# A change to a kernel

A Trainium2 kernel in Tile. Each change is traced through the code before it is run; then its result is given, and at the end why.

## The inputs

The reference program's inputs, by name, type and shape:

~~~text
x: float32 [2, 512, 512]
ctx_512: float32 [2, 1024, 128]
L0_xattn_Wq: float32 [2048, 512]
L0_xattn_w_kc_q: float32 [16, 128, 384]
L0_xattn_w_kc_kv: float32 [16, 128, 128]
L0_xattn_W_qr: float32 [16, 384, 64]
L0_xattn_W_kr: float32 [16, 128, 64]
L0_xattn_Wo: float32 [512, 2048]
L0_ffn_gate_w: float32 [2048, 512]
L0_ffn_gate_b: float32 [2048]
L0_ffn_val_w: float32 [2048, 512]
L0_ffn_val_b: float32 [2048]
L0_ffn_out_w: float32 [512, 2048]
L0_ffn_out_b: float32 [512]
~~~

## The kernel

This version passes the check below.

~~~python
from contextlib import ExitStack
import numpy as np
import concourse.bacc as bacc
import concourse.bass as bass
import concourse.tile as tile
from concourse import bass_isa, mybir
from concourse._compat import with_exitstack
from concourse.bass_utils import run_bass_kernel_spmd
from concourse.masks import make_identity
F32 = mybir.dt.float32
F32R = mybir.dt.float32r
F16 = mybir.dt.float16
BF16 = mybir.dt.bfloat16
I32 = mybir.dt.int32
AF = mybir.ActivationFunctionType
ALU = mybir.AluOpType
AX = mybir.AxisListType
B, S, L, DIM = 2, 512, 1024, 512
H, K, DC, DCQ, R = 16, 128, 128, 384, 64
HID = 4 * DIM
NT = B * S // 128
P = 128
WA = 4 * K + DCQ
WALL = WA + 3 * R + DC + DIM
MAGIC = 12582912.0
ATT = 2.0 ** 15
def sb(t):
    return t.bitcast(F32)
@with_exitstack
def cross_attention_ffn(ctx: ExitStack, tc, x, ctxt, wall, wkr, tq, tk, fw, fbias, out):
    nc = tc.nc
    pool = lambda name, bufs, **kw: ctx.enter_context(tc.tile_pool(name=name, bufs=bufs, **kw))
    const = pool("const", 1)
    big = pool("big", 1)
    psc = pool("psc", 2, space=bass.MemoryType.PSUM)
    psa = pool("psa", 2, space=bass.MemoryType.PSUM)
    psb = pool("psb", 2, space=bass.MemoryType.PSUM)
    dram = pool("dram", 1, space=bass.MemoryType.DRAM)
    small = pool("small", 4)
    def bank(p, name):
        return p.tile([P, 512], F32, tag=p.name, name=name)
    ident = const.tile([P, P], F32, name="ident")
    make_identity(nc, ident)
    ones = const.tile([P, P], F32, name="ones")
    nc.gpsimd.memset(ones, 1.0)
    x1 = const.tile([P, NT, DIM], F32, name="x1")
    kvh = const.tile([P, B, L // P, DC], F16, name="kvh")
    kvl = const.tile([P, B, L // P, DC], F16, name="kvl")
    inv = const.tile([P, 1], F32, name="inv")
    kd = [dram.tile([P, 2, B * L], F32, name=f"kd{p}") for p in range(H // 2)]
    fd = [dram.tile([P, 4 * HID], BF16, name=f"fd{n}") for n in range(3)]
    fg = const.tile([P, 3, 2], F32, name="fg")
    def rstd_of(var, n, name):
        v = small.tile([P, n], F32, name=f"v_{name}", tag=f"v{n}")
        nc.vector.tensor_scalar(v, var, 1e-5, None, ALU.add)
        s = small.tile([P, n], F32, name=f"s_{name}", tag=f"s{n}")
        nc.scalar.activation(s, v, AF.Sqrt)
        y = small.tile([P, n], F32, name=f"y_{name}", tag=f"y{n}")
        nc.vector.reciprocal(y, s)
        t = small.tile([P, n], F32, name=f"t_{name}", tag=f"t{n}")
        nc.vector.tensor_tensor(t, y, y, ALU.mult)
        nc.vector.tensor_tensor(t, t, v, ALU.mult)
        nc.vector.tensor_scalar(t, t, -0.5, 1.5, ALU.mult, ALU.add)
        nc.vector.tensor_tensor(y, y, t, ALU.mult)
        return y
    def stats(src, mv, name):
        st = small.tile([P, 6], F32, name=f"bn_{name}", tag="bn")
        nc.vector.bn_stats(st, src)
        nc.vector.bn_aggr(mv, st)
    att = ExitStack()
    apool = lambda name, bufs: att.enter_context(tc.tile_pool(name=name, bufs=bufs))
    tab = apool("tab", 1)
    wraw = apool("wraw", 1)
    wspl = apool("wspl", 2)
    wobp = apool("wobp", 1)
    wop = apool("wop", 3)
    raw_of, w_of, wo_of = {}, {}, {}
    def load_raw(h):
        raw = wraw.tile([P, WALL], F32, tag="raw", name=f"raw{h}")
        nc.sync.dma_start(raw, wall[h])
        raw_of[h] = raw
    def split_a(h):
        raw = raw_of[h]
        whi = wspl.tile([P, WA], F32R, tag="whi", name=f"whi{h}")
        wlo = wspl.tile([P, WA], F32R, tag="wlo", name=f"wlo{h}")
        wr = wspl.tile([P, 3, 2 * R], F32R, tag="wr", name=f"wr{h}")
        w_of[h] = (whi, wlo, wr)
        nc.gpsimd.tensor_scalar(whi, raw[:, 0:WA], 1.0, 0.0, ALU.mult, ALU.add)
        nc.gpsimd.tensor_tensor(wlo, raw[:, 0:WA], sb(whi), ALU.subtract)
        rq = raw[:, WA:WA + 3 * R].rearrange("p (c r) -> p c r", c=3)
        nc.scalar.copy(wr[:, :, 0:R], rq)
        nc.gpsimd.tensor_tensor(wr[:, :, R:2 * R], rq, sb(wr[:, :, 0:R]), ALU.subtract)
    def split_b(h):
        raw = raw_of.pop(h)
        bh = wobp.tile([P, DC + DIM], F32R, tag="bh", name=f"bh{h}")
        bl = wobp.tile([P, DC + DIM], F32R, tag="bl", name=f"bl{h}")
        rb = raw[:, WA + 3 * R:]
        nc.scalar.copy(bh, rb)
        nc.gpsimd.tensor_tensor(bl, rb, sb(bh), ALU.subtract)
        ps = bank(psb, f"wops{h}")
        for n, (a, c) in enumerate(((bh, bh), (bh, bl), (bl, bh))):
            nc.tensor.matmul(ps, lhsT=a[:, 0:DC], rhs=c[:, DC:], start=n == 0, stop=n == 2)
        woh = wop.tile([P, DIM], F32R, tag="woh", name=f"woh{h}")
        wol = wop.tile([P, DIM], F32R, tag="wol", name=f"wol{h}")
        nc.scalar.activation(woh, ps, AF.Copy, scale=inv)
        nc.vector.scalar_tensor_tensor(wol, ps, inv, sb(woh), ALU.mult, ALU.subtract)
        wo_of[h] = (woh, wol)
    cosq = tab.tile([P, 3, S], F32, name="cosq")
    sinq = tab.tile([P, 3, S], F32, name="sinq")
    hidh = big.tile([P, 4, B * S], F32R, tag="hidh", name="hidh")
    hidl = big.tile([P, 4, B * S], F32R, tag="hidl", name="hidl")
    with tc.tile_pool(name="set1", bufs=1) as s1, tc.tile_pool(name="set3", bufs=3) as s3:
        cs = s1.tile([P, B * L], F32, name="cs")
        cw = s1.tile([P, B * L], F32, name="cw")
        ck = s1.tile([P, 2, L], F32, name="ck")
        kvt = s1.tile([P, B * L], F32, name="kvt")
        khi = s1.tile([P, B * L], F32R, name="khi")
        klo = s1.tile([P, B * L], F32R, name="klo")
        wk = s1.tile([P, H * R], F32, name="wk")
        wkh = s1.tile([P, H * R], F32R, name="wkh")
        wkl = s1.tile([P, H * R], F32R, name="wkl")
        for q in range(2):
            cols = slice(q * L, (q + 1) * L)
            nc.sync.dma_start(ck[:, q, :], tk[:, q, :])
            nc.sync.dma_start(cs[:, cols], ctxt[:, cols])
            nc.scalar.dma_start(cw[0:64, cols], ctxt[64:128, cols])
            nc.scalar.dma_start(cw[64:128, cols], ctxt[0:64, cols])
        nc.sync.dma_start(wk, wkr)
        for t in range(0, NT, 2):
            nc.sync.dma_start(x1[:, t:t + 2, :], x[t * P:(t + 2) * P, :].rearrange("(t p) c -> p t c", p=P))
        load_raw(0)
        nc.scalar.dma_start(cosq, tq[:, 0])
        nc.scalar.dma_start(sinq, tq[:, 1])
        nc.scalar.copy(wkh, wk)
        nc.gpsimd.tensor_tensor(wkl, wk, sb(wkh), ALU.subtract)
        for q in range(4):
            cols = slice(q * 512, (q + 1) * 512)
            tcol = slice((q % 2) * 512, (q % 2) * 512 + 512)
            nc.vector.tensor_tensor(kvt[:, cols], cs[:, cols], ck[:, 0, tcol], ALU.mult)
            nc.gpsimd.tensor_tensor(cw[:, cols], cw[:, cols], ck[:, 1, tcol], ALU.mult)
            nc.vector.tensor_tensor(kvt[:, cols], kvt[:, cols], cw[:, cols], ALU.add)
            nc.scalar.copy(khi[:, cols], kvt[:, cols])
            nc.vector.tensor_tensor(klo[:, cols], kvt[:, cols], sb(khi[:, cols]), ALU.subtract)
        mv = const.tile([P, NT, 2], F32, name="mv")
        for t in range(NT):
            stats(x1[:, t, :], mv[:, t, :], f"ln1_{t}")
        rs = rstd_of(mv[:, :, 1], NT, "ln1")
        for t in range(NT):
            hid = s3.tile([P, DIM], F32, tag="hid", name=f"hid{t}")
            nc.vector.tensor_scalar(hid, x1[:, t, :], mv[:, t, 0:1], rs[:, t:t + 1], ALU.subtract, ALU.mult)
            ps = bank(psb, f"hidps{t}")
            for c in range(4):
                nc.tensor.transpose(ps[:, c * P:(c + 1) * P], hid[:, c * P:(c + 1) * P], ident)
            pv = ps.rearrange("p (c s) -> p c s", c=4)
            cols = slice(t * P, (t + 1) * P)
            nc.scalar.copy(hidh[:, :, cols], pv)
            nc.vector.tensor_tensor(hidl[:, :, cols], pv, sb(hidh[:, :, cols]), ALU.subtract)
        am = small.tile([P, 1], F32, name="am", bufs=1)
        nc.vector.tensor_reduce(am, kvt, AX.X, ALU.max, apply_absolute_value=True)
        ama = small.tile([P, 1], F32, name="ama", bufs=1)
        nc.gpsimd.partition_all_reduce(ama, am, P, bass_isa.ReduceOp.max)
        nc.vector.tensor_scalar(ama, ama, 1e-30, None, ALU.max)
        p2 = small.tile([P, 1], F32, name="p2", bufs=1)
        nc.vector.tensor_scalar(p2.bitcast(I32), ama.bitcast(I32), 0x7F800000, None, ALU.bitwise_and)
        kscale = small.tile([P, 1], F32, name="kscale", bufs=1)
        nc.vector.tensor_scalar(inv, p2, 2.0 ** -14, None, ALU.mult)
        nc.vector.reciprocal(kscale, inv)
        nc.vector.tensor_scalar(inv, inv, 1.0 / ATT, None, ALU.mult)
        for q in range(4):
            ps = bank(psb, f"kvps{q}")
            for c in range(4):
                o = q * 512 + c * P
                nc.tensor.transpose(ps[:, c * P:(c + 1) * P], kvt[:, o:o + P], ident)
            dst = slice((q % 2) * 4, (q % 2) * 4 + 4)
            pv = ps.rearrange("p (c d) -> p c d", c=4)
            nc.scalar.activation(kvh[:, q // 2, dst, :], pv, AF.Copy, scale=kscale)
            nc.vector.scalar_tensor_tensor(kvl[:, q // 2, dst, :], pv, kscale, kvh[:, q // 2, dst, :], ALU.mult, ALU.subtract)
        for p in range(H // 2):
            for q in range(4):
                cols = slice(q * 512, (q + 1) * 512)
                ps = bank(psa, f"kps{p}_{q}")
                wc = slice(p * P, (p + 1) * P)
                for n, (a, c) in enumerate(((wkh, khi), (wkh, klo), (wkl, khi))):
                    nc.tensor.matmul(ps, lhsT=a[:, wc], rhs=c[:, cols], start=n == 0, stop=n == 2)
                k2 = s3.tile([P, 2, 512], F32R, tag="k2", name=f"k2_{p}_{q}")
                nc.scalar.copy(k2[:, 0, :], ps)
                nc.vector.tensor_tensor(k2[:, 1, :], ps, sb(k2[:, 0, :]), ALU.subtract)
                nc.sync.dma_start(kd[p][:, :, cols], sb(k2))
        split_a(0)
        split_b(0)
    qk = apool("qk", 1)
    cp = apool("cp", 2)
    up = apool("up", 2)
    lp = apool("lp", 3)
    hp = apool("hp", 3)
    t1p = apool("t1p", 2)
    ttp = apool("ttp", 1)
    kst = apool("kst", 2)
    ep = apool("ep", 2)
    etp = apool("etp", 3)
    cst = apool("cst", 4)
    fwp = apool("fwp", 2)
    fbp = apool("fbp", 1)
    NI = B * H
    t1_of, ks_of, et_of, c_of, q_of, rope_of = {}, {}, {}, {}, {}, {}
    def load_keys(i):
        h, b = i // B, i % B
        src = kd[h // 2]
        r = (h % 2) * 64
        cols = slice(b * L, (b + 1) * L)
        ks = kst.tile([P, L], F32R, tag="ks", name=f"ks{i}")
        nc.sync.dma_start(sb(ks[0:64, :]), src[r:r + 64, 0, cols])
        nc.sync.dma_start(sb(ks[64:128, :]), src[r:r + 64, 1, cols])
        ks_of[i] = ks
    def q_down(i):
        h, b = i // B, i % B
        whi, wlo, _ = w_of[h]
        cols = slice(b * S, (b + 1) * S)
        ps = bank(psa, f"qps{i}")
        n = 0
        for c in range(4):
            wc = slice(c * K, (c + 1) * K)
            for a, m in ((whi, hidh), (whi, hidl), (wlo, hidh)):
                nc.tensor.matmul(ps, lhsT=a[:, wc], rhs=m[:, c, cols], start=n == 0, stop=n == 11)
                n += 1
        qh = qk.tile([P, S], F32R, tag="qh", name=f"qh{i}")
        ql = qk.tile([P, S], F32R, tag="ql", name=f"ql{i}")
        nc.scalar.copy(qh, ps)
        nc.vector.tensor_tensor(ql, ps, sb(qh), ALU.subtract)
        q_of[i] = (qh, ql)
    def q_up(i):
        h = i // B
        whi, wlo, _ = w_of[h]
        qh, ql = q_of.pop(i)
        us, cs, hs = {}, {}, []
        def rotate(j):
            u, c = us.pop(j), cs.pop(j)
            nc.gpsimd.tensor_tensor(c, c, sinq[:, j, :], ALU.mult)
            nc.gpsimd.tensor_tensor(u, u, c, ALU.add)
            hi = hp.tile([P, S], F32R, tag="h", name=f"h{i}_{j}")
            lo = lp.tile([P, S], F32R, tag="l", name=f"l{i}_{j}")
            nc.scalar.copy(hi, u)
            nc.gpsimd.tensor_tensor(lo, u, sb(hi), ALU.subtract)
            hs.append((j, hi, lo))
        for j in range(3):
            ps = bank(psa, f"bps{i}_{j}")
            wc = slice(4 * K + j * P, 4 * K + (j + 1) * P)
            for n, (a, m) in enumerate(((whi, qh), (whi, ql), (wlo, qh))):
                nc.tensor.matmul(ps, lhsT=a[:, wc], rhs=m, start=n == 0, stop=n == 2)
            cc = cp.tile([P, S], F32, tag="c", name=f"c{i}_{j}")
            if j < 2:
                nc.scalar.copy(cc, ps)
                cs[1 - j] = cc
            else:
                nc.scalar.copy(cc[0:64, :], ps[64:128, :])
                nc.scalar.copy(cc[64:128, :], ps[0:64, :])
                cs[2] = cc
            u = up.tile([P, S], F32, tag="u", name=f"u{i}_{j}")
            nc.vector.tensor_tensor(u, ps, cosq[:, j, :], ALU.mult)
            us[j] = u
            if j == 1:
                rotate(1)
                rotate(0)
        rotate(2)
        rope_of[i] = hs
    def q_rank(i):
        h = i // B
        wr = w_of[h][2]
        ps = bank(psa, f"rps{i}")
        n = 0
        for j, hi, lo in rope_of.pop(i):
            for m in (hi, lo):
                nc.tensor.matmul(ps, lhsT=wr[:, j, :], rhs=m, start=n == 0, stop=n == 5)
                n += 1
        t1 = t1p.tile([P, S], F32R, tag="t1", name=f"t1_{i}")
        t2 = t1p.tile([64, S], F32R, tag="t2", name=f"t2_{i}")
        t = ttp.tile([P, S], F32, tag="t", name=f"tt_{i}")
        nc.scalar.copy(t1[0:64, :], ps[0:64, :])
        nc.scalar.copy(t1[64:128, :], ps[0:64, :])
        nc.vector.tensor_tensor(t[64:128, :], ps[0:64, :], sb(t1[0:64, :]), ALU.subtract)
        nc.vector.tensor_tensor(t2, t[64:128, :], ps[64:128, :], ALU.add)
        t1_of[i] = (t1, t2)
    def attend(i, st):
        t1, t2 = t1_of[i]
        ks = ks_of[i]
        if st % 2 == 0:
            et_of[i, st // 2] = etp.tile([P, 2, L // P, 2 * P], F16, tag="et", name=f"et{i}_{st}")
        et = et_of[i, st // 2]
        rows = slice(st * P, (st + 1) * P)
        half = slice((st % 2) * P, (st % 2) * P + P)
        ps = psc.tile([P, L], F32, tag="sc", name=f"sc{i}_{st}")
        for n in range(2):
            nc.tensor.matmul(ps[:, n * 512:(n + 1) * 512], lhsT=t1[:, rows], rhs=ks[:, n * 512:(n + 1) * 512], start=True, stop=False)
        for n in range(2):
            nc.tensor.matmul(ps[:, n * 512:(n + 1) * 512], lhsT=t2[:, rows], rhs=ks[0:64, n * 512:(n + 1) * 512], start=False, stop=True)
        m = small.tile([P, 3], F32, tag="m", name=f"m{i}_{st}")
        nc.vector.tensor_reduce(m[:, 0:1], ps, AX.X, ALU.max, negate=True)
        nc.scalar.activation(ps, ps, AF.Exp, bias=m[:, 0:1], accum_out=m[:, 1:2])
        nc.vector.tensor_scalar(m[:, 2:3], m[:, 1:2], 1.0 / ATT, None, ALU.mult)
        nc.vector.reciprocal(m[:, 2:3], m[:, 2:3])
        e = ep.tile([P, 2, L], F16, tag="e", name=f"e{i}_{st}")
        nc.scalar.activation(e[:, 0, :], ps, AF.Copy, scale=m[:, 2:3])
        nc.vector.scalar_tensor_tensor(e[:, 1, :], ps, m[:, 2:3], e[:, 0, :], ALU.mult, ALU.subtract)
        nc.sync.dma_start_transpose(et.rearrange("p a c s -> p (a c) s")[:, :, half], e.rearrange("p a l -> p (a l)"))
    cps = {}
    def mix(i, part):
        b = i % B
        et = et_of.pop((i, part))
        if part == 0:
            cps[i] = bank(psb, f"cps{i}")
        ps = cps[i]
        cols = slice(part * 2 * P, (part + 1) * 2 * P)
        for c in range(8):
            for n, (a, m) in enumerate(((kvh, 0), (kvh, 1), (kvl, 0))):
                nc.tensor.matmul(ps[:, cols], lhsT=a[:, b, c, :], rhs=et[:, m, c, :], start=c == 0 and n == 0, stop=c == 7 and n == 2)
        if part == 1:
            ch = cst.tile([P, S], F32R, tag="ch", name=f"ch{i}")
            cl = cst.tile([P, S], F32R, tag="cl", name=f"cl{i}")
            nc.scalar.copy(ch, ps)
            nc.vector.tensor_tensor(cl, ps, sb(ch), ALU.subtract)
            c_of[i] = (ch, cl)
            cps.pop(i)
    def project(pair, b, st):
        ps = bank(psb, f"ops{pair}_{b}_{st}")
        rows = slice(st * P, (st + 1) * P)
        n = 0
        for h in (2 * pair, 2 * pair + 1):
            ch, cl = c_of[h * B + b]
            woh, wol = wo_of[h]
            for a, w in ((ch, woh), (ch, wol), (cl, woh)):
                nc.tensor.matmul(ps, lhsT=a[:, rows], rhs=w, start=n == 0, stop=n == 5)
                n += 1
        t = b * 4 + st
        nc.vector.tensor_tensor(x1[:, t, :], ps, x1[:, t, :], ALU.add)
    NP = 16
    FP = 4 * HID // NP
    fsum = {}
    def weight_sum(n, p):
        if p == 0:
            fsum[n] = small.tile([P, NP], F32, tag="fsum", name=f"fsum{n}", bufs=2)
        w = fwp.tile([P, FP], F32, tag="fw", name=f"fs{n}_{p}")
        nc.sync.dma_start(w, fw[n][:, p * FP:(p + 1) * FP])
        nc.scalar.activation(w, w, AF.Abs, accum_out=fsum[n][:, p:p + 1])
        if p == NP - 1:
            tot = small.tile([P, 1], F32, tag="ftot", name=f"ftot{n}", bufs=2)
            nc.vector.tensor_reduce(tot, fsum[n], AX.X, ALU.add)
            ps = bank(psb, f"fps{n}")
            nc.tensor.matmul(ps[:, 0:1], lhsT=ones, rhs=tot, start=True, stop=True)
            g = small.tile([P, 2], F32, tag="fgs", name=f"fgs{n}", bufs=2)
            nc.vector.tensor_scalar(g[:, 0:1], ps[:, 0:1], 1.0 / (4 * HID * P), 1e-5, ALU.mult, ALU.max)
            nc.vector.tensor_scalar(fg[:, n, 0:1], g[:, 0:1], 1.0 / 127.0, None, ALU.mult)
            nc.vector.tensor_scalar(g[:, 1:2], g[:, 0:1], -0.5, None, ALU.mult)
            nc.vector.tensor_scalar(g[:, 0:1], g[:, 0:1], 0.5, None, ALU.mult)
            fsum[n] = g
    def weight_tern(n, p):
        g = fsum[n]
        w = fwp.tile([P, FP], F32, tag="fw", name=f"ft{n}_{p}")
        nc.sync.dma_start(w, fw[n][:, p * FP:(p + 1) * FP])
        lt = fbp.tile([P, FP], BF16, tag="lt", name=f"lt{n}_{p}")
        nc.vector.tensor_scalar(lt, w, g[:, 1:2], None, ALU.is_lt)
        nc.vector.scalar_tensor_tensor(lt, w, g[:, 0:1], lt, ALU.is_gt, ALU.subtract)
        nc.sync.dma_start(fd[n][:, p * FP:(p + 1) * FP], lt)
    fill = []
    for n in range(3):
        fill += [lambda n=n, p=p: weight_sum(n, p) for p in range(NP)]
        fill += [lambda n=n, p=p: weight_tern(n, p) for p in range(NP)]
    load_keys(0)
    load_raw(1)
    q_down(0)
    q_up(0)
    q_rank(0)
    todo = []
    for i in range(NI + 1):
        h, b = i // B, i % B
        if i < NI:
            attend(i, 0)
            if i + 1 < NI:
                load_keys(i + 1)
                q_down(i + 1)
            attend(i, 1)
            if i + 1 < NI:
                q_up(i + 1)
        if i:
            mix(i - 1, 0)
        if i < NI:
            attend(i, 2)
        if i:
            mix(i - 1, 1)
        if i < NI:
            attend(i, 3)
            if i + 1 < NI:
                q_rank(i + 1)
        if i and ((i - 1) // B) % 2:
            todo += [(((i - 1) // B) // 2, (i - 1) % B, st) for st in range(4)]
        for _ in range(2 if i < NI - 1 else len(todo)):
            if todo:
                project(*todo.pop(0))
        if i < NI and b == 0 and h + 1 < H:
            split_a(h + 1)
            split_b(h + 1)
            if h + 2 < H:
                load_raw(h + 2)
        for _ in range(3):
            if fill:
                fill.pop(0)()
    assert not todo and not fill
    att.close()
    ff = pool("ff", 1)
    f2 = pool("f2", 2)
    wgv = [big.tile([P, 4, HID], BF16, tag=t, name=f"w{t}") for t in ("hidh", "hidl")]
    for n in range(2):
        nc.sync.dma_start(wgv[n], fd[n].rearrange("p (c f) -> p c f", c=4))
    wout = ff.tile([P, 16, DIM], BF16, name="wout")
    nc.sync.dma_start(wout, fd[2].rearrange("p (c f) -> p c f", c=16))
    bias = ff.tile([P, 2 * HID + DIM], F32, name="bias")
    nc.scalar.dma_start(bias, fbias.to_broadcast((P, 2 * HID + DIM)))
    def quantize(src, n, name):
        am = small.tile([P, 1], F32, tag="qam", name=f"am_{name}")
        nc.vector.tensor_reduce(am, src, AX.X, ALU.max, apply_absolute_value=True)
        nc.vector.tensor_scalar(am, am, 1e-5, None, ALU.max)
        sc = small.tile([P, 1], F32, tag="qsc", name=f"sc_{name}")
        nc.vector.reciprocal(sc, am)
        nc.vector.tensor_scalar(sc, sc, 127.0, None, ALU.mult)
        nc.vector.tensor_scalar(src, src, sc, MAGIC, ALU.mult, ALU.add)
        q = f2.tile([P, n], BF16, tag=f"q{n}", name=f"q_{name}")
        nc.vector.tensor_scalar(q, src, MAGIC, None, ALU.subtract)
        qt = f2.tile([P, n // P, P], BF16, tag=f"qt{n}", name=f"qt_{name}")
        nc.sync.dma_start_transpose(qt, q)
        return am, qt
    def ff_in(t):
        mv = small.tile([P, 2], F32, tag="mv2", name=f"mv2_{t}")
        stats(x1[:, t, :], mv, f"ln2_{t}")
        rs = rstd_of(mv[:, 1:2], 1, f"ln2_{t}")
        y = f2.tile([P, DIM], F32, tag="y", name=f"y{t}")
        nc.vector.tensor_scalar(y, x1[:, t, :], mv[:, 0:1], rs, ALU.subtract, ALU.mult)
        am, qt = quantize(y, DIM, f"in{t}")
        sc = small.tile([P, 2], F32, tag="sc2", name=f"sc2_{t}")
        for n in range(2):
            nc.vector.tensor_tensor(sc[:, n:n + 1], am, fg[:, n, 0:1], ALU.mult)
        nc.gpsimd.tensor_tensor(x1[:, t, :], x1[:, t, :], bias[:, 2 * HID:], ALU.add)
        return qt, sc
    def ff_hidden(t, qt, sc):
        hd = f2.tile([P, HID], F32, tag="hd", name=f"hd{t}")
        for j in range(4):
            cols = slice(j * 512, (j + 1) * 512)
            ps = psc.tile([P, 2, 512], F32, tag="sc", name=f"gv{t}_{j}")
            for n in range(2):
                for c in range(4):
                    nc.tensor.matmul(ps[:, n, :], lhsT=qt[:, c, :], rhs=wgv[n][:, c, cols], start=c == 0, stop=c == 3)
            g = f2.tile([P, 512], F32, tag="g", name=f"g{t}_{j}")
            v = f2.tile([P, 512], F32, tag="v", name=f"vv{t}_{j}")
            nc.vector.scalar_tensor_tensor(g, ps[:, 0, :], sc[:, 0:1], bias[:, cols], ALU.mult, ALU.add)
            nc.scalar.activation(g, g, AF.Silu)
            nc.vector.scalar_tensor_tensor(v, ps[:, 1, :], sc[:, 1:2], bias[:, HID + j * 512:HID + (j + 1) * 512], ALU.mult, ALU.add)
            nc.gpsimd.tensor_tensor(hd[:, cols], g, v, ALU.mult)
        return quantize(hd, HID, f"h{t}")
    def ff_out(t, am, qt):
        ps = bank(psb, f"fo{t}")
        for c in range(16):
            nc.tensor.matmul(ps, lhsT=qt[:, c, :], rhs=wout[:, c, :], start=c == 0, stop=c == 15)
        sc = small.tile([P, 1], F32, tag="sc3", name=f"sc3_{t}")
        nc.vector.tensor_tensor(sc, am, fg[:, 2, 0:1], ALU.mult)
        o = f2.tile([P, DIM], F32, tag="of", name=f"of{t}")
        nc.vector.scalar_tensor_tensor(o, ps, sc, x1[:, t, :], ALU.mult, ALU.add)
        nc.sync.dma_start(out[t * P:(t + 1) * P, :], o)
    nxt = ff_in(0)
    pend = None
    for t in range(NT):
        cur = nxt
        if t + 1 < NT:
            nxt = ff_in(t + 1)
        hq = ff_hidden(t, *cur)
        if pend is not None:
            ff_out(*pend)
        pend = (t, *hq)
    ff_out(*pend)
def _table(length, dim):
    e = np.arange(0, dim, 2, dtype=np.float32) / np.float32(dim)
    inv = np.float32(1.0) / np.power(10000.0, e.astype(np.float64)).astype(np.float32)
    f = (np.arange(length, dtype=np.float32)[:, None] * inv[None, :]).astype(np.float32).astype(np.float64)
    sgn = np.where(np.arange(dim) < dim // 2, -1.0, 1.0)[:, None]
    cos = np.repeat(np.cos(f), 2, axis=-1).T
    sin = np.repeat(np.sin(f), 2, axis=-1).T * sgn
    return cos.astype(np.float32), sin.astype(np.float32)
def kernel(**inp):
    a = {k: np.asarray(v) for k, v in inp.items()}
    x = np.ascontiguousarray(a["x"]).reshape(B * S, DIM)
    ctxt = np.ascontiguousarray(a["ctx_512"].reshape(B * L, DC).T)
    perm = np.concatenate([np.arange(0, 128), np.arange(192, 320), np.arange(128, 192), np.arange(320, 384)])
    wq = a["L0_xattn_Wq"].reshape(H, K, 4, P).transpose(0, 3, 2, 1).reshape(H, P, 4 * K)
    wu = a["L0_xattn_w_kc_q"][:, :, perm]
    wr = a["L0_xattn_W_qr"][:, perm, :].reshape(H, 3, P, R).transpose(0, 2, 1, 3).reshape(H, P, 3 * R)
    wv = a["L0_xattn_w_kc_kv"]
    wo = a["L0_xattn_Wo"].T.reshape(H, K, DIM)
    wall = np.ascontiguousarray(np.concatenate([wq, wu, wr, wv, wo], axis=2))
    wkr = np.ascontiguousarray(a["L0_xattn_W_kr"].transpose(1, 0, 2).reshape(DC, H * R))
    cq, sq = _table(S, DCQ)
    tq = np.stack([t[perm].reshape(3, P, S).transpose(1, 0, 2) for t in (cq, sq)], axis=1)
    tk = np.stack(_table(L, DC), axis=1)
    fw = [
        a[n].T.reshape(-1, P, a[n].shape[0]).transpose(1, 0, 2).reshape(P, 4 * HID)
        for n in ("L0_ffn_gate_w", "L0_ffn_val_w", "L0_ffn_out_w")
    ]
    fbias = np.concatenate([a["L0_ffn_gate_b"], a["L0_ffn_val_b"], a["L0_ffn_out_b"]])[None, :]
    arrays = {"x": x, "ctxt": ctxt, "wall": wall, "wkr": wkr, "tq": tq, "tk": tk, "fg": fw[0], "fv": fw[1], "fo": fw[2], "fb": fbias}
    arrays = {k: np.ascontiguousarray(v) for k, v in arrays.items()}
    nc = bacc.Bacc("TRN2", target_bir_lowering=False, num_devices=1)
    d = {k: nc.dram_tensor(f"in_{k}", v.shape, mybir.dt.from_np(v.dtype), kind="ExternalInput").ap() for k, v in arrays.items()}
    out = nc.dram_tensor("out", (B * S, DIM), F32, kind="ExternalOutput").ap()
    with tile.TileContext(nc) as tc:
        cross_attention_ffn(tc, d["x"], d["ctxt"], d["wall"], d["wkr"], d["tq"], d["tk"], [d["fg"], d["fv"], d["fo"]], d["fb"], out)
    r = run_bass_kernel_spmd(nc, [{f"in_{k}": v for k, v in arrays.items()}], core_ids=[0])
    return r.results[0]["out"].reshape(B, S, DIM)
~~~

## The check

Each version is built for the chip and then run in the instruction-level simulator with its race detector on. The run must end, and the outputs must be finite and agree with the reference within bounds. A version can fail by a data race, a semaphore race, a deadlock, NaN or inf, wrong values, a read of memory that it has not written, or a refusal by the build. The simulator fills memory that was never written with NaN and refuses most reads of bytes that still belong to an earlier tile. Tile gives a tile its slot at its first write; tiles of one tag take their slots in the order in which the code first writes them, while other ready work may be reordered; a deadlock over slots is found when the kernel is built.

## Change 1, to the kernel above

~~~diff
--- before.py
+++ after.py
@@ -364,11 +364,20 @@
     for n in range(3):
         fill += [lambda n=n, p=p: weight_sum(n, p) for p in range(NP)]
         fill += [lambda n=n, p=p: weight_tern(n, p) for p in range(NP)]
+    def weights(h):
+        if h < H:
+            split_a(h)
+            split_b(h)
+            if h + 1 < H:
+                load_raw(h + 1)
+    load_raw(1)
     load_keys(0)
-    load_raw(1)
     q_down(0)
     q_up(0)
     q_rank(0)
+    weights(1)
+    q_down(1)
+    q_up(1)
     todo = []
     for i in range(NI + 1):
         h, b = i // B, i % B
@@ -376,10 +385,12 @@
             attend(i, 0)
             if i + 1 < NI:
                 load_keys(i + 1)
-                q_down(i + 1)
+                q_rank(i + 1)
+            if i + 2 < NI:
+                q_down(i + 2)
             attend(i, 1)
-            if i + 1 < NI:
-                q_up(i + 1)
+            if i + 2 < NI:
+                q_up(i + 2)
         if i:
             mix(i - 1, 0)
         if i < NI:
@@ -388,18 +399,13 @@
             mix(i - 1, 1)
         if i < NI:
             attend(i, 3)
-            if i + 1 < NI:
-                q_rank(i + 1)
         if i and ((i - 1) // B) % 2:
             todo += [(((i - 1) // B) // 2, (i - 1) % B, st) for st in range(4)]
         for _ in range(2 if i < NI - 1 else len(todo)):
             if todo:
                 project(*todo.pop(0))
-        if i < NI and b == 0 and h + 1 < H:
-            split_a(h + 1)
-            split_b(h + 1)
-            if h + 2 < H:
-                load_raw(h + 2)
+        if i < NI and b == 1:
+            weights(h + 2)
         for _ in range(3):
             if fill:
                 fill.pop(0)()
~~~

### Trace

1. The diff, hunk by hunk.
- Hunk 1: adds `weights(h)` (`split_a`, `split_b`, then `load_raw(h + 1)`); moves `load_raw(1)` first; the prologue gains `weights(1)`, `q_down(1)`, `q_up(1)`. Tags: raw (1 slot), whi/wlo/wr (2), bh/bl (1), woh/wol (3), qh/ql (1), h/l (3), c/u (2), psa, psb.
- Hunk 2: in trip i, `q_rank(i + 1)` follows `attend(i, 0)`; `q_down` and `q_up` run for i+2. Tags: t1/t2 (2), t (1), qh/ql, h/l, c/u, psa.
- Hunk 3: removes the late `q_rank`; weights are split at `b == 1` for head h+2, where before it was `b == 0` for head h+1.
No pool size, shape or operand type changes.

2. Do the dictionary lookups succeed? `raw_of[1]` comes from `load_raw(1)`; `weights(1)` pops it and loads raw2. `weights(h + 2)` at trip 1 uses raw2 and loads raw3; at trip 27 (h=13) `weights(15)` uses raw15, loaded at trip 25. At trips 29 and 31, `if h < H` is false. `q_down(i + 2)` needs head i//2+1: trip 0 needs head 1 (prologue), trip 2 needs head 2 (end of trip 1), trip 29 needs head 15 (trip 27). `q_rank(i + 1)` pops `rope_of[i + 1]`, set by `q_up` in trip i-1 or the prologue. Every key exists.

3. Do h and l (`hp = apool("hp", 3)`, `lp = apool("lp", 3)`) fit? Each `q_up` writes three of each, and only `q_rank` reads them. Prologue: `q_up(0)`, `q_rank(0)`, `q_up(1)`. Trip i: `q_rank(i + 1)` stands before `q_up(i + 2)`. The three slots are read before they are wanted again. `qh`/`ql` are read by the `q_up` that follows each `q_down`, so one slot suffices.

4. Do t1/t2 (`t1p = apool("t1p", 2)`) fit? In trip i, `t1_i` is read by `attend(i, 0..3)` and `t1_{i+1}` is written after `attend(i, 0)`. Its slot is that of `t1_{i-1}`, last read by `attend(i - 1, 3)`. Two live tiles, two slots.

5. Do whi/wlo/wr (`wspl = apool("wspl", 2)`) fit? `split_a(h + 2)` at the end of trip 2h+1 needs the slot of head h. `whi{h}` is last read by `q_up(2h + 1)` in trip 2h-1 (the prologue for h=0), `wr{h}` by `q_rank(2h + 1)` in trip 2h. Both precede the split in the code.

6. woh/wol: `wop = apool("wop", 3)`. The only readers are the matmuls of `project`, `for h in (2 * pair, 2 * pair + 1)`, so pair 0 holds `woh0` and `woh1` until its last call. The `todo` list by hand, appended when `((i - 1) // B) % 2` is 1, two popped per trip:
- trip 1 end: `weights(2)` writes `woh2`; three slots now hold heads 0, 1, 2.
- trip 3: (3-1)//2 = 1, adds (0,0,0..3), issues (0,0,0), (0,0,1). Then `b == 1`, h=1: `weights(3)` writes `woh3`.
- trip 4: adds (0,1,0..3), issues (0,0,2), (0,0,3).
- trip 5: issues (0,1,0), (0,1,1); then `weights(4)` writes `woh4`.
- trip 6: issues (0,1,2), (0,1,3), the last reads of `woh0` and `woh1`.
`woh3` is a fourth live tile: its write, `nc.scalar.activation(woh, ps, AF.Copy, scale=inv)`, waits for the release of `woh0` or `woh1`, which needs `project(0, 1, 3)` of trip 6. In the passing code `split_b(3)` stood at the end of trip 4, also ahead of trips 5 and 6, and `split_b(4)` at the end of trip 6. A late release is therefore survivable through reordering, and the question is whether anything those projects need depends on `woh3`.

7. What do the projects need? Each takes `bank(psb, f"ops{pair}_{b}_{st}")`, and `bank` uses `tag=p.name`, so `wops`, `cps`, `fps` and `ops` tiles share the two slots of `psb = pool("psb", 2, ...)` and are first written in code order. `wops3` is read by the write of `woh3` and `wol3`, so it keeps one slot until `woh3` is written. The psb tiles after it have one slot among them.

8. The passing code on that one slot. After `wops3` (end of trip 4) come `cps4`, `ops0_1_0`, `ops0_1_1`, `cps5`, `ops0_1_2`, `ops0_1_3`, with `fps0` among them, and only then `wops4`. Each drains alone: `cps` into ch/cl (four slots; `ch4` takes the slot of `ch0`, released by (0,0,3) in trip 4), `ops` into `x1`. `ops0_1_3` precedes `wops4`, so `woh0` and `woh1` are freed, and both `woh3` and `woh4` find slots.

9. The changed code on that one slot. psb order from the end of trip 3: `wops3`; trip 4 `cps3`, `ops0_0_2`, `ops0_0_3`; trip 5 `cps4`, `ops0_1_0`, `ops0_1_1`, `wops4`; trip 6 `cps5`, `ops0_1_2`, `ops0_1_3`. The fills: three per trip, `weight_sum(0, 15)` is fill 15, trip 5, so `fps0` comes after `wops4`. The tiles up to `ops0_1_1` pass through the free slot. Can `wops4` be written? It needs `bh4`/`bl4`; the single bh/bl slot is released by the matmuls into `wops3`, which finish without `woh3`, and raw4 loads once raw3's readers end. `split_a(4)` needs head 2's slot, released by trip 4 at the latest. So `wops4` takes the second slot, and code order puts its first write before that of `ops0_1_2`.

10. The cycle. `wops4` is released by the writes of `woh4`/`wol4`, which need a wop slot and come after `woh3` in tag order. `woh3` needs a slot held by `woh0`, `woh1` or `woh2`. `woh0` and `woh1` are still to be read by `project(0, 1, 2)` and `project(0, 1, 3)`; `woh2` by pair 1, whose projects start at trip 7. All of these need a psb slot after `wops4`, and both slots are held by `wops3` and `wops4`. No reordering of other work breaks this: woh3 waits on ops0_1_3, which waits on wops3 or wops4, which wait on woh3.

11. Remaining places. The psa tiles run `rps{i+1}`, `qps{i+2}`, `bps{i+2}_0..2`, each read into tiles whose slots steps 3 and 4 free. `ks{i+1}` keeps its place with two slots. The prologue's `weights(1)` writes `woh1` into a free slot, and `wops1` drains at once. raw2 is loaded after `split_b(1)` has read raw1. The removed `q_rank` block carried only its tile dependencies, which follow it to the new place. At the tail, `q_down(31)` and `q_up(31)` run in trip 29 and `q_rank(31)` in trip 30, ahead of `attend(31, 0)`.

12. Weighing. No race, unwritten read or wrong index was found; the arithmetic is unchanged. The one fault is the slot cycle of step 10 between the three wop slots and the two psb slots, closed at the end of trip 5 by `wops4` standing before `ops0_1_2`. It rests on the stated order of first writes within a tag, holds on every schedule, and should be found when the kernel is built. The forecast is a deadlock.

Verdict before the run: it deadlocks (chance of passing: 4 in 100).

### Result

The version deadlocked.

~~~text
DeadlockException: Deadlock detected!
Tile ft0_2_2254 (needed by I-2255, InstDMACopy from kernel.py::358) is waiting for a slot of tag 'fw' of pool 'fwp' (bufs=2); all of that tag's slots are held by ft0_0_2038, ft0_1_2044.
Tile woh3_1573 (needed by I-1575, InstActivation from kernel.py::105) is waiting for a slot of tag 'woh' of pool 'wop' (bufs=3); all of that tag's slots are held by woh0_589, woh1_728, woh2_1142.
Tile fps0_2031 (needed by I-2032, InstMatmult from kernel.py::348) is waiting for a slot of tag 'psb' of pool 'psb' (bufs=2); all of that tag's slots are held by wops3_1569, wops4_2016.
Tile raw7_2960 (needed by I-2961, InstDMACopy from kernel.py::80) is waiting for a slot of tag 'raw' of pool 'wraw' (bufs=1); all of that tag's slots are held by raw6_2495.
Tile bh6_2948 (needed by I-2950, InstTensorCopy from kernel.py::98) is waiting for a slot of tag 'bh' of pool 'wobp' (bufs=1); all of that tag's slots are held by bh5_2483.
Tile ks9_2530 (needed by I-2531, InstDMACopy from kernel.py::212) is waiting for a slot of tag 'ks' of pool 'kst' (bufs=2); all of that tag's slots are held by ks7_2065, ks8_2287.
Tile et6_2_2181 (needed by I-2195, InstDmaTransposeAnt from kernel.py::304) is waiting for a slot of tag 'et' of pool 'etp' (bufs=3); all of that tag's slots are held by et5_0_1801, et5_2_1932, et6_0_2050.
Tile sc7_2_2404 (needed by I-2405, InstMatmult from kernel.py::293) is waiting for a slot of tag 'sc' of pool 'psc' (bufs=2); all of that tag's slots are held by sc7_0_2273, sc7_1_2321.
Tile e7_0_2283 (needed by I-2284, InstActivation from kernel.py::302) is waiting for a slot of tag 'e' of pool 'ep' (bufs=2); all of that tag's slots are held by e6_2_2192, e6_3_2234.
Tile t1_9_2540 (needed by I-2543, InstTensorCopy from kernel.py::278) is waiting for a slot of tag 't1' of pool 't1p' (bufs=2); all of that tag's slots are held by t1_7_2075, t1_8_2297.
[cut]
~~~

## Trying a fix

Step 10 found this cycle: `woh3_1573` waits on `woh0_589`, `woh1_728`, `woh2_1142`; `wops3_1569` and `wops4_2016` hold both psb slots, stopping `fps0_2031` and later projects. Moving only `split_b` back to its passing trips restores step 8's order and keeps early queries; the message is cut.

~~~diff
--- before.py
+++ after.py
@@ -365,10 +365,4 @@
         fill += [lambda n=n, p=p: weight_sum(n, p) for p in range(NP)]
         fill += [lambda n=n, p=p: weight_tern(n, p) for p in range(NP)]
-    def weights(h):
-        if h < H:
-            split_a(h)
-            split_b(h)
-            if h + 1 < H:
-                load_raw(h + 1)
     load_raw(1)
     load_keys(0)
@@ -376,5 +370,5 @@
     q_up(0)
     q_rank(0)
-    weights(1)
+    split_a(1)
     q_down(1)
     q_up(1)
@@ -405,6 +399,10 @@
             if todo:
                 project(*todo.pop(0))
-        if i < NI and b == 1:
-            weights(h + 2)
+        if i < NI and b == 0 and h + 1 < H:
+            split_b(h + 1)
+            if h + 2 < H:
+                load_raw(h + 2)
+        if i < NI and b == 1 and h + 2 < H:
+            split_a(h + 2)
         for _ in range(3):
             if fill:
~~~

`split_b(3)` returns to trip 4 and `split_b(4)` to trip 6, after `project(0, 1, 3)`, so `wops3` alone keeps a psb slot. `split_a(4)` in trip 5 needs raw4, which waits only for the bh/bl reads of raw3, and head 2's split slot, free after trip 4. Pool sizes stay. The remaining risk is a fault in the earlier query work that the deadlock hid; steps 3 to 5 count against it, so a pass is likely. Chance of passing: 90 in 100.

The patched version passed the check.

The pass confirms that the slot cycle is gone and that the parts of the change which the patch keeps hide no second fault that the check finds; the patched version was not run on a chip. The patch cures the fault, gives up the early `split_b` and keeps the early queries. "Moving only `split_b`" is false: `load_raw` moves with it. "waits only for the bh/bl reads of raw3" is false too: `split_a(3)` also reads raw3.

## Why change 1 failed

The deciding rule is the check's: tiles of one tag are first written in code order. A wait of `woh3` alone does no harm. Before the change, `project(0, 1, 3)` stood ahead of `split_b(4)`, so the projects that free `woh0` and `woh1` got their `psb` tiles through the one free slot before `wops4` could take it.

On a chip. The build stops while the instructions are being ordered, so no program exists and nothing reaches a chip.

The trace in hindsight. Steps 9 and 10 decided it, and both hold. Two earlier steps overstate who reads a tile: step 3 says that only `q_rank` reads h and l, but `rotate` inside `q_up` also reads `hi` through `sb(hi)`, and step 6 calls the matmuls of `project` the only readers of woh, but `split_b` also reads `woh` when it writes `wol`. Step 11 says that the psa tiles are read into tiles whose slots steps 3 and 4 free, but the `bps` tiles are read into the c and u tiles, and `rps` also into the `t` tile, which those steps do not treat. None of these slips changes the forecast, because the extra readers of `hi` and `woh` run in the same call that writes them, and the cycle does not pass through c, u or `t`. The waits of `woh4` and `ops0_1_2` do not appear in the printed part of the message and rest on the code order. The failing version never ran, so only its build message bears on step 11: `woh1_728` holds a slot and both psb slots are held by later tiles, so the `woh1` of `weights(1)` found its slot and `wops1` gave its slot back. The patched version keeps the query schedule of hunk 2 and passed, which bears out the part of step 11 on psa; it does not test the part on `weights(1)`, since the patch replaces that call by `split_a(1)`. The trace named no second fault, and the pass showed none.

To carry over. When a change moves a producer earlier so that its output tile must wait for a pool slot, list in code order the tiles of each tag whose slot it holds while waiting. Check that the readers which free the awaited slot get the tiles they need of that tag before producers that wait in the same way hold all its slots.
